# A change to a kernel

A Trainium2 kernel in raw Bass. Each change is traced through the code before it is run; then its result is given, and at the end why.

## The inputs

From the reference program:

~~~python
kernel_name = 'mk_xattn_ffn_d4_seqx_r4_09db22'
~~~

The reference program's inputs, by name, type and shape:

~~~text
x: float32 [4, 512, 256]
ctx_1024: float32 [4, 64, 256]
L0_xattn_Wq: float32 [256, 256]
L0_xattn_bq: float32 [256]
L0_xattn_Wkv: float32 [256, 512]
L0_xattn_bkv: float32 [512]
L0_xattn_Wo: float32 [256, 256]
L0_xattn_bo: float32 [256]
L0_ffn_router_w: float32 [256, 8]
L0_ffn_gate_proj: float32 [8, 256, 704]
L0_ffn_up_proj: float32 [8, 256, 704]
L0_ffn_down_proj: float32 [8, 704, 256]
L1_xattn_fm_w: float32 [16, 16]
L1_xattn_fm_b: float32 [16]
L1_xattn_fc_w: float32 [256, 512]
L1_xattn_fc_b: float32 [256]
L1_ffn_w_ln1: float32 [256]
L1_ffn_w_ln2: float32 [256]
L1_ffn_W_kvd: float32 [256, 64]
L1_ffn_W_qd: float32 [256, 64]
L1_ffn_W_ku: float32 [64, 128]
L1_ffn_W_qu: float32 [64, 128]
L1_ffn_W_vu: float32 [64, 256]
L1_ffn_W_ropeq: float32 [64, 128]
L1_ffn_W_ropek: float32 [256, 128]
L1_ffn_W_o: float32 [256, 256]
L1_ffn_Wg_s: float32 [256, 256]
L1_ffn_Wu_s: float32 [256, 256]
L1_ffn_Wd_s: float32 [256, 256]
L1_ffn_Wg_r: float32 [7, 256, 256]
L1_ffn_Wu_r: float32 [7, 256, 256]
L1_ffn_Wd_r: float32 [7, 256, 256]
L1_ffn_W_router: float32 [256, 7]
L1_ffn_routing_bias: float32 [7]
L2_ffn_w_gate: float32 [704, 256]
L2_ffn_w_up: float32 [704, 256]
L2_ffn_w_down: float32 [256, 704]
L3_xattn_w_q: float32 [256, 256]
L3_xattn_b_q: float32 [256]
L3_xattn_w_k: float32 [256, 256]
L3_xattn_b_k: float32 [256]
L3_xattn_w_v: float32 [256, 256]
L3_xattn_b_v: float32 [256]
L3_xattn_w_o: float32 [256, 256]
L3_xattn_b_o: float32 [256]
L3_ffn_Wg: float32 [256, 8]
L3_ffn_W1: float32 [8, 256, 512]
L3_ffn_W2: float32 [8, 256, 512]
L3_ffn_W3: float32 [8, 512, 256]
~~~

## The kernel

This version passes the check below. Parts that the changes do not touch are left out, as marked.

~~~python
from contextlib import ExitStack
import numpy as np
import concourse.bass as bass
from concourse import mybir
ALU = mybir.AluOpType
ACT = mybir.ActivationFunctionType
F32 = mybir.dt.float32
BF16 = mybir.dt.bfloat16
I32 = mybir.dt.int32
U32 = mybir.dt.uint32
AX_X = mybir.AxisListType.X
P = 128
B, S, D = 4, 512, 256
T = B * S // P
TB = S // P
KC = D // P
L = 64
H, HD = 16, 16
HC = H // KC
SCALE = HD ** -0.5
LAT = 64
HH = HD // 2
NE = 8
TOP = 2
LN_EPS, RMS_EPS, L2_EPS = 1e-5, 1e-5, 1e-12
ROUTED = (TOP * B * S + NE * (P - 1)) // P
SLOTS = ROUTED * P
NEG = -1.0e30
FP4_BLOCK = 16
CONST = {}
def _constants():
    p = np.arange(P)
    parts = {
        "ident": np.eye(P),
        "before": (p[:, None] < p[None, :]),
        "ones": np.ones((P, P)),
        "causal": np.where(p[:, None] >= p[None, :], 0.0, NEG),
        "head8": (p[:, None] // HD == np.arange(HC)[None, :]),
        "head4": (p[:, None] % (P // 2) // HD == np.arange(HC // 2)[None, :]),
        "parity": (p[:, None] // L == np.arange(2)[None, :]),
        "side": (p[:, None] % (2 * HD) // HD == np.arange(2)[None, :]),
# ... lines 42 to 47 stand in the diff
        "tri8": np.tile((np.arange(NE)[None, :] < np.arange(NE)[:, None]).ravel(), (P, 1)),
        "iota128": np.tile(np.arange(P), (P, 1)),
        "tiles": np.tile(np.arange(T), (P, 1)),
        "place": p[:, None],
        "iota64": np.tile(np.arange(L), (P, 1)),
    }
    r = p // H
    inv = np.float32(1.0) / np.float32(10000.0) ** (np.arange(0, HH, 2, dtype=np.float32) / np.float32(HH))
    freqs = np.arange(S, dtype=np.float32)[None, :] * inv[r % (HH // 2)][:, None].astype(np.float32)
    parts["cos"] = np.cos(freqs)
    parts["sin"] = np.sin(freqs)
    at = 0
    for k, v in parts.items():
        CONST[k] = (at, at + v.shape[1])
        at += v.shape[1]
    return np.concatenate([np.asarray(v, np.float32) for v in parts.values()], axis=1)
def positive(n):
    return not isinstance(n, int) or n > 0
def within(n, count):
    return n if isinstance(n, int) else n.with_bounds(min_val=0, max_val=count - 1)
class Semaphores:
    def __init__(self, nc, stage, tag):
        self.nc, self.tag, self.made = nc, tag, []
# ... lines 71 to 78 left out
def bcast(ap, axis, n):
    ap = ap.unsqueeze(axis)
    shape = list(ap.shape)
    shape[axis] = n
    return ap.broadcast_to(shape)
# ... lines 84 to 87 left out
def build(nc, ctx, ins, out):
    def sb(name, shape, dt=F32):
        return ctx.enter_context(nc.sbuf_tensor(name, shape, dt))
    consts = sb("consts", [P, ins["consts"].shape[1]])
    def const(k):
        return consts[:, CONST[k][0]:CONST[k][1]]
    ident, ones = const("ident"), const("ones")
# ... lines 95 to 102 left out
    ident_h = sb("ident_h", [P, P], BF16)
    causal_h = sb("causal_h", [P, P], BF16)
    before_h, ones_h = sb("before_h", [P, P], BF16), sb("ones_h", [P, P], BF16)
    x_rows = nc.dram_tensor("x_rows", [B * S, D], F32, kind="Internal").ap()
# ... lines 107 to 131 left out
    def spread(name, n):
        t = sb(f"s_{name}", [P, n])
        loads.append((t[:], ins[name].partition_broadcast(P)))
        return t
    first_weights = sb("first_weights", [P, 10 * D])
    def first_matrix(name, at, n_out):
        t = first_weights[:, at:at + KC * n_out].rearrange("p (k n) -> p k n", k=KC)
# ... lines 139 to 155 left out
    w.ku, w.qu, w.vu = rows("L1_ffn_W_ku", LAT, H * HH), rows("L1_ffn_W_qu", LAT, H * HH), rows("L1_ffn_W_vu", LAT, D)
# ... lines 157 to 159 left out
    for h in range(HC):
        at = h % 4 * 2 * HD + h // 4 * HD
# ... lines 162 to 169 left out
    with ExitStack() as st:
# ... lines 171 to 174 left out
        tp = st.enter_context(nc.psum_tensor("ctx_tp", [P, KC, B * L], F32))
        ctx_load = st.enter_context(nc.sbuf_tensor("ctx_load", [P, B * L // P, D], F32))
        with nc.Block() as block:
# ... lines 178 to 191 left out
            def _(dve):
                dve.wait_ge(loaded, 16 * FIRST)
                nc.vector.tensor_tensor(w.fm[:].rearrange("p (h d) -> p h d", d=HD), bcast(fm_rows[:], 1, HC),
                                        bcast(const("head8"), 2, HD), ALU.mult).then_inc(made, 1)
                nc.vector.tensor_copy(ident_h[:], ident).then_inc(prep, 1)
                nc.vector.tensor_copy(causal_h[:], const("causal")).then_inc(prep, 1)
                nc.vector.tensor_copy(before_h[:], const("before")).then_inc(prep, 1)
# ... lines 199 to 205 left out
                nc.vector.tensor_copy(ctxT[:].rearrange("p k b l -> p k (b l)"), tp[:]).then_inc(prep, 1)
# ... lines 207 to 216 left out
    def normalise(tag, x, xn, rms_weight=None, router=None, stats=None, stats_of_xn=None, arriving=None):
        with ExitStack() as st:
            sem = Semaphores(nc, st, tag)
            tmp = lambda n, s: st.enter_context(nc.sbuf_tensor(f"{tag}_{n}", s, F32))
            stats_done, step, rooted, xn_ready, turned, copied = (sem(n) for n in (
# ... lines 222 to 225 left out
            tp = [st.enter_context(nc.psum_tensor(f"{tag}_tp{j}", [P, KC, P], F32)) for j in range(4)]
# ... lines 227 to 231 left out
            with nc.Block() as block:
# ... lines 233 to 237 left out
                def _(dve):
# ... lines 239 to 263 left out
                    nc.vector.reciprocal(rstd[:], root[:]).then_inc(step, 1)
# ... lines 265 to 316 left out
    def cross_attention(tag, wq, wk, wv, wo, bq, bk, bv, bo, features=False, loads=()):
        SG = 2 if features else 1
        VD = HD * SG
        OC = H * VD // P
        PAIRS = H // 2
        QC, HQ = KC * SG, HC // SG
        with ExitStack() as st:
            sem = Semaphores(nc, st, tag)
            tmp = lambda n, s: st.enter_context(nc.sbuf_tensor(f"{tag}_{n}", s, F32))
            ps = lambda n, s: st.enter_context(nc.psum_tensor(f"{tag}_{n}", s, F32))
            kd = tmp("kd", [P, B, QC, HQ, L])
            vd = tmp("vd", [P, B, PAIRS, 2, VD])
            sc = [ps(f"sc{j}", [P, KC, HC * L]) for j in range(2)]
            ob = [ps(f"ob{j}", [P, H * VD]) for j in range(2)]
            qb, yb = ps("qb", [P, 4, P]), ps("yb", [P, D])
            prep = st.enter_context(ExitStack())
            tmp_p = lambda n, s: prep.enter_context(nc.sbuf_tensor(f"{tag}_{n}", s, F32))
            kT, vt, vz = tmp_p("kT", [P, QC, B, L]), tmp_p("vt", [P, B, H, VD]), tmp_p("vz", [P, B, D])
            k_made, k_done, k_spread, v_made, v_done, v_exp, v_spread = (sem(n) for n in (
                "kmade", "kdone", "kspread", "vmade", "vdone", "vexp", "vspread"))
            with nc.Block() as block:
# ... lines 338 to 359 left out
                def _(act):
                    if features:
                        act.wait_ge(k_made, 1)
                        for c in range(KC):
                            nc.scalar.activation(kT[:, 2 * c:2 * c + 2].rearrange("p g b l -> p (g b l)"), ob[c][:], ACT.Exp,
                                                 bias=w.fmb_signs[:, 0:1]).then_inc(k_done, 1)
                        for b in range(B):
                            act.wait_ge(v_done, b + 1)
                            for s in range(SG):
                                nc.scalar.activation(vt[:, b, :, s * HD:(s + 1) * HD],
                                                     vz[:, b, :].rearrange("p (h d) -> p h d", d=HD), ACT.Exp,
                                                     scale=(1.0, -1.0)[s]).then_inc(v_exp, 1)
# ... lines 372 to 412 left out
            pr = [tmp(f"pr{j}", [P, H, L]) for j in range(2)]
            pT, ho, hoT = tmp("pT", [P, PAIRS, P]), tmp("ho", [P, H, VD]), tmp("hoT", [P, OC, P])
            mx, sm = tmp("mx", [P, H]), tmp("sm", [P, H])
            rs = [tmp(f"rs{j}", [P, H]) for j in range(2)]
            q_made, q_done, sc_made, max_done, less_done, exp_done, sum_done, rec_done, pt_made, pt_half, o_made, \
                o_done, ot_made, ot_done, y_made, added = (sem(n) for n in (
# ... lines 419 to 421 left out
            with nc.Block() as block:
# ... lines 423 to 429 left out
                def _(pe):
# ... lines 431 to 466 left out
                    def values(t, j, b):
                        for half in range(2):
                            pe.wait_ge(pt_half, t * 2 + half + 1)
                            for r in range(half * 4, half * 4 + 4):
                                last = nc.tensor.matmul(ob[j][:, r * 2 * VD:(r + 1) * 2 * VD], pT[:, r, :],
                                                        vd[:, b, r].rearrange("p a d -> p (a d)"), start=True, stop=True)
                        last.then_inc(o_made, 1)
# ... lines 474 to 514 left out
                    def copy_outputs(t, j):
                        act.wait_ge(ot_made, t + 1)
                        nc.scalar.copy(hoT[:].rearrange("p c q -> p (c q)"), ob[j][:]).then_inc(ot_done, 1)
# ... lines 518 to 557 left out
                    def divide(t, j):
                        dve.wait_ge(rec_done, t + 1)
                        dve.wait_ge(o_made, t + 1)
                        nc.vector.tensor_tensor(ho[:], ob[j][:].rearrange("p (h d) -> p h d", d=VD),
                                                bcast(rs[j][:], 2, VD), ALU.mult).then_inc(o_done, 1)
# ... lines 563 to 593 left out
    def cross_attention_turned(tag, wq, wk, wv, wo, bq, bk, bv, bo, loads=()):
        ROWS = 4
        R = P // ROWS
        UT = 2
        U = UT * P
        UNITS = T // UT
        PER_B = S // U
        PAIRS = H // 2
        assert R == 2 * HD and P == 2 * L
        with ExitStack() as st:
            sem = Semaphores(nc, st, tag)
            tmp = lambda n, s: st.enter_context(nc.sbuf_tensor(f"{tag}_{n}", s, F32))
            ps = lambda n, s: st.enter_context(nc.psum_tensor(f"{tag}_{n}", s, F32))
# ... lines 607 to 609 left out
            nm = tmp("nm", [P, UT, P])
            bank = [ps(f"sc{r}", [P, 2, U]) for r in range(ROWS)]
            qb, ob, rb = (ps(n, [P, KC, U]) for n in ("qb", "ob", "rb"))
# ... lines 613 to 615 left out
            tmp_p = lambda n, s: prep.enter_context(nc.sbuf_tensor(f"{tag}_{n}", s, F32))
# ... lines 617 to 650 left out
                            nc.vector.tensor_tensor(kd[:, b, g], bcast(kT[:, g, b, :], 1, 2), bcast(const("side"), 2, L), ALU.mult)
# ... lines 652 to 657 left out
            nmT, pT, hoT = tmp("nmT", [P, U]), tmp("pT", [P, ROWS, KC, U]), tmp("hoT", [P, KC, U])
            ho, rc = tmp("ho", [P, KC, U]), tmp("rc", [P, P])
            q_made, q_done, s_made, max_done, nm_turned, nm_copied, st_made, exp_done, o_made, o_copied, sums_made, rec_done, \
                rec_spread, o_done, y_made, added = (sem(n) for n in (
                    "q", "qd", "s", "max", "nt", "nc", "st", "exp", "o", "oc", "sum", "rec", "spread", "od", "y", "added"))
            tile = lambda r: slice(r * R, (r + 1) * R)
            with nc.Block() as block:
# ... lines 665 to 671 left out
                def _(pe):
# ... lines 673 to 711 left out
                    def values(u):
                        pe.wait_ge(exp_done, (u + 1) * ROWS)
                        pe.wait_ge(nm_copied, min(u + 2, UNITS))
                        if u >= 1:
                            pe.wait_ge(o_copied, u)
                        for g in range(KC):
                            for r in range(ROWS):
                                last = nc.tensor.matmul(ob[tile(r), g, :], vd[:, u // PER_B, g * ROWS + r].rearrange("p a d -> p (a d)"),
                                                        pT[:, r, g, :], start=True, stop=True)
                        last.then_inc(o_made, 1)
                        if u >= 1:
                            pe.wait_ge(o_done, u)
                        for v in range(UT * KC):
                            t, g = v // KC, v % KC
                            for r in range(ROWS):
                                last = nc.tensor.matmul(rb[tile(r), 0, 0:P], sum_to[:, v, :], pT[:, r, g, t * P:(t + 1) * P],
                                                        start=(v == 0), stop=(v == UT * KC - 1))
                        last.then_inc(sums_made, 1)
                    def spread(u):
                        pe.wait_ge(rec_done, u + 1)
                        for v in range(UT * KC):
                            t, g = v // KC, v % KC
                            for r in range(ROWS):
                                last = nc.tensor.matmul(rb[tile(r), g, t * P:(t + 1) * P], spread_to[tile(r), v, :], rc[tile(r), :],
                                                        start=True, stop=True)
                        last.then_inc(rec_spread, 1)
# ... lines 738 to 768 left out
                def _(act):
# ... lines 770 to 776 left out
                    def copy_maxima(u):
                        act.wait_ge(nm_turned, u + 1)
                        nc.scalar.copy(nmT[:], ob[:, 0, :]).then_inc(nm_copied, 1)
                    def copy_outputs(u):
                        act.wait_ge(o_made, u + 1)
                        if u >= 1:
                            act.wait_ge(o_done, u)
                        nc.scalar.copy(ho[:], ob[:]).then_inc(o_copied, 1)
                    def exponentials(u):
                        if u >= 1:
                            act.wait_ge(sums_made, u)
                        for r in range(ROWS):
                            act.wait_ge(st_made, u * ROWS + r + 1)
                            nc.scalar.activation(pT[:, r], bank[r][:], ACT.Exp).then_inc(exp_done, 1)
# ... lines 791 to 804 left out
                def _(dve):
                    def maxima(u):
                        if u >= 1:
                            dve.wait_ge(nm_turned, u)
                        for r in range(ROWS):
                            dve.wait_ge(s_made, u * ROWS + r + 1)
                            nc.vector.tensor_reduce(nm[:, :, r * R:r * R + 2 * KC],
                                                    bank[r][:].rearrange("p t (h l) -> p t h l", l=L), AX_X, ALU.max,
                                                    negate=True).then_inc(max_done, 1)
                    def invert(u):
                        dve.wait_ge(sums_made, u + 1)
                        nc.vector.reciprocal(rc[:], rb[:, 0, 0:P]).then_inc(rec_done, 1)
                    def divide(u):
                        dve.wait_ge(rec_spread, u + 1)
                        dve.wait_ge(o_copied, u + 1)
                        if u >= 1:
                            dve.wait_ge(y_made, u)
                        nc.vector.tensor_tensor(hoT[:], rb[:], ho[:], ALU.mult).then_inc(o_done, 1)
                    def add(u):
                        dve.wait_ge(y_made, u + 1)
# ... lines 825 to 846 left out
    def latent_attention(tag, x):
# ... lines 848 to 850 left out
        with ExitStack() as st:
            sem = Semaphores(nc, st, tag)
            tmp = lambda n, s: st.enter_context(nc.sbuf_tensor(f"{tag}_{n}", s, F32))
            ps = lambda n, s: st.enter_context(nc.psum_tensor(f"{tag}_{n}", s, F32))
# ... lines 855 to 858 left out
            def load_stacks(sp, o):
                for n, order in enumerate((K_PARTS, Q_PARTS)):
                    for g, part in enumerate(order):
                        sp.dma_start(stack[n][g * HD:(g + 1) * HD, (o % 2) * HC:(o % 2 + 1) * HC, :],
                                     parts[n, part, o // KC, :, o % KC * HC:(o % KC + 1) * HC, :]).then_inc(stack_in, 16)
# ... lines 864 to 874 left out
            with ExitStack() as s2:
                sem2 = Semaphores(nc, s2, f"{tag}p")
                ps2 = lambda n, s: s2.enter_context(nc.psum_tensor(f"{tag}p_{n}", s, F32))
                tmp2 = lambda n, s: s2.enter_context(nc.sbuf_tensor(f"{tag}p_{n}", s, F32))
# ... lines 879 to 882 left out
                split_step = sem2("split_step")
                split_done = [sem2(f"split_{n}") for n in "kq"]
                stored = [[sem2(f"stored_{n}{j}") for j in range(2)] for n in "kq"]
# ... lines 886 to 888 left out
                lat_made, lat_done, kx_made, kr_made, qx_made, qr_made, plain_made, cos_k, sin_k, cos_q, sin_q, k_done, \
                    q_done, v_made, v_done = (sem2(n) for n in ("lat", "latd", "kx", "kr", "qx", "qr", "pl", "ck", "sk", "cq",
                                                                "sq", "k", "q", "v", "vd"))
                PLAIN, ROPE = 0, 1
                with nc.Block() as block:
                    @block.tensor
                    def _(pe):
# ... lines 896 to 927 left out
                        with pe.Fori(1, B) as b:
# ... lines 929 to 931 left out
                    def _(act):
                        with act.Fori(0, B) as b:
                            for n in range(2):
                                act.wait_ge(lat_made, b * 2 + n + 1)
                                nc.scalar.copy(lat[n][:], lp[n][0:LAT, :]).then_inc(lat_done, 1)
                            act.wait_ge(v_made, b + 1)
                            nc.scalar.copy(va[:, bass.ts(b, TB), :, :].rearrange("p t h d -> p t (h d)"), vp[:])\
                                .then_inc(v_done, 1)
                    @block.vector
                    def _(dve):
                        def rotate(b):
                            dve.wait_ge(kx_made, b + 1)
                            nc.vector.tensor_tensor(t1[0], pa[0][:], const("cos"), ALU.mult).then_inc(cos_k, 1)
                            dve.wait_ge(kr_made, b + 1)
                            nc.vector.tensor_tensor(t2[0], pr_[0][:], const("sin"), ALU.mult).then_inc(sin_k, 1)
                            dve.wait_ge(qx_made, b + 1)
                            nc.vector.tensor_tensor(t1[1], pa[1][:], const("cos"), ALU.mult).then_inc(cos_q, 1)
                            dve.wait_ge(qr_made, b + 1)
                            nc.vector.tensor_tensor(t2[1], pr_[1][:], const("sin"), ALU.mult).then_inc(sin_q, 1)
# ... lines 951 to 976 left out
                        with dve.Fori(0, B) as b:
# ... lines 978 to 981 left out
                    def _(pool):
                        with pool.Fori(0, B) as b:
                            for n, (both, done) in enumerate(((sin_k, k_done), (sin_q, q_done))):
# ... lines 985 to 994 left out
                            for n in range(2):
                                sp.wait_ge(split_done[n], o + 2)
                                sp.dma_start(rows[n, o], split[n][:, o % 2, :, :]).then_inc(stored[n][o % 2], 16)
                            if o == 3:
                                for n in range(2):
                                    for kind in range(2):
                                        sp.wait_ge(stored[n][kind], 32)
                                load_stacks(sp, 0)
                        for n in range(2):
                            for kind in range(2):
                                sp.wait_ge(stored[n][kind], 16 * (B + 1))
            weights.close()
            yT = xnT
            SIDE = 4
            TILE = P // SIDE
            assert HC == 2 * SIDE and TILE == 2 * HD
            BLOCKS = TB * (TB + 1) // 2
            room = xn[:].rearrange("p t d -> p (t d)")
            pr = room[:, 0:2 * BLOCKS * P].rearrange("p (j c) -> p j c", j=2)
            vz = room[:, 2 * BLOCKS * P:2 * BLOCKS * P + TB * HC * TILE].rearrange("p (k h c) -> p k h c", k=TB, h=HC)
            with ExitStack() as s2:
                sem2 = Semaphores(nc, s2, f"{tag}a")
                ps2 = lambda n, s: s2.enter_context(nc.psum_tensor(f"{tag}a_{n}", s, F32))
# ... lines 1018 to 1092 stand in the diff
                                if not (first and h == 0):
                                    act.wait_ge(t_made, n * 3)
# ... lines 1095 to 1190 stand in the diff
                        chunk(0, first=True)
                        with pe.Fori(1, CHUNKS - 1) as o:
# ... lines 1193 to 1198 stand in the diff
            sem = Semaphores(nc, st, tag)
            BANKS = 4
            op = [st.enter_context(nc.psum_tensor(f"{tag}_op{j}", [P, D], F32)) for j in range(BANKS)]
            made, added = sem("made"), sem("added")
            with nc.Block() as block:
                @block.tensor
                def _(pe):
                    for t in range(T):
                        if t >= BANKS:
                            pe.wait_ge(added, t - BANKS + 1)
                        for k in range(KC):
                            last = nc.tensor.matmul(op[t % BANKS][:], yT[:, k, t * P:(t + 1) * P], wo[:, k, :], start=(k == 0),
                                                    stop=(k == KC - 1))
                        last.then_inc(made, 1)
                @block.vector
                def _(dve):
                    for t in range(T):
                        dve.wait_ge(made, t + 1)
                        nc.vector.tensor_tensor(x[:, t, :], op[t % BANKS][:], x[:, t, :], ALU.add).then_inc(added, 1)
                        if t:
                            dve.wait_ge(added, t)
                            nc.vector.bn_stats(st6[:, t - 1, :], x[:, t - 1, :])
                    dve.wait_ge(added, T)
                    nc.vector.bn_stats(st6[:, T - 1, :], x[:, T - 1, :])
    def experts(tag, layer, x, wr, w_gate, w_up, w_down, F, rms_weight=None, shared=None, bias=None, outer=None,
# ... lines 1224 to 1228 left out
        with ExitStack() as st:
# ... lines 1230 to 1234 left out
            with ExitStack() as s2:
                lp = s2.enter_context(nc.psum_tensor(f"{tag}_lp", [P, T, NE], F32))
                normalise(f"{tag}n", x, xn, rms_weight, (lp, wr, E), st6)
                route(tag, lp, E, wt, slot, owner, token, bias, x, outer)
# ... lines 1239 to 1241 left out
            with ExitStack() as s2:
# ... lines 1243 to 1248 left out
                with nc.Block() as block:
                    if beside is not None:
# ... lines 1251 to 1254 left out
                        def _(act):
                            beside.copy(act)
                    @block.gpsimd
                    def _(pool):
                        if beside is not None:
                            beside.clear(pool)
                        for n in range(T * TOP):
                            if n >= RING:
                                pool.wait_ge(used, n - RING + 1)
                            pool.indirect_dma_start(got[:, n % RING, :], None, y_slots[0:NB * P, :], bass.IndirectOffsetOnAxis(
# ... lines 1265 to 1284 left out
    def shared_expert(tag, w_gate, w_up, w_down, F, into):
        FC = F // P
        with ExitStack() as st:
            sem = Semaphores(nc, st, tag)
            tmp = lambda n, s: st.enter_context(nc.sbuf_tensor(f"{tag}_{n}", s, F32))
            ps = lambda n, s: st.enter_context(nc.psum_tensor(f"{tag}_{n}", s, F32))
# ... lines 1291 to 1293 left out
            loaded, gate_made, up_made, sg_done, h_done, y_made, added = (sem(n) for n in (
                "loaded", "gate", "up", "sg", "h", "y", "added"))
            with nc.Block() as block:
# ... lines 1297 to 1301 left out
                def _(pe):
# ... lines 1303 to 1315 left out
                    def down(b):
                        pe.wait_ge(h_done, b + 1)
                        for g in range(2):
                            if b:
                                pe.wait_ge(added, b * 2 + g - 1)
                            for t in range(2):
                                for f in range(FC):
                                    at = (g * 2 + t) * P
                                    last = nc.tensor.matmul(yp[g][:, t, :], hT[b % 2][:, f, at:at + P], wd[:, f, :],
                                                            start=(f == 0), stop=(f == FC - 1))
                            last.then_inc(y_made, 1)
# ... lines 1327 to 1343 left out
                def _(dve):
                    def hidden(b):
                        dve.wait_ge(sg_done, b + 1)
                        dve.wait_ge(up_made, b + 1)
                        if b >= 2:
                            dve.wait_ge(y_made, b * 2 - 2)
# ... lines 1350 to 1352 left out
                    def add(b):
                        for g in range(2):
                            dve.wait_ge(y_made, b * 2 + g + 1)
# ... lines 1356 to 1362 left out
    def route(tag, lp, E, wt, slot, owner, token, bias, x, outer):
        NB = ROUTED
        with ExitStack() as st:
            sem = Semaphores(nc, st, f"{tag}r")
            tmp = lambda n, s, dt=F32: st.enter_context(nc.sbuf_tensor(f"{tag}r_{n}", s, dt))
            ps = lambda n, s: st.enter_context(nc.psum_tensor(f"{tag}r_{n}", s, F32))
# ... lines 1369 to 1373 left out
            cnt, over, nb, part, first = tmp("cnt", [P, NE]), tmp("over", [P, NE, T]), tmp("nb", [P, NE]), \
# ... lines 1375 to 1377 left out
            rank, count = ps("rank", [P, T, NE]), ps("count", [P, NE])
            place_i, place, at_i, at = ([tmp(f"{n}{k}", [P, T], dt) for k in range(TOP)] for n, dt in (
# ... lines 1380 to 1386 left out
            lg_done, prob_done, max_done, idx_done, step, ranked, counted, weighed = (sem(n) for n in (
                "lgd", "prob", "max", "idx", "step", "rank", "count", "wt"))
            with nc.Block() as block:
# ... lines 1390 to 1419 left out
                def _(act):
# ... lines 1421 to 1423 left out
                    else:
                        act.wait_ge(weighed, 1)
                        for k in range(TOP):
                            nc.scalar.activation(wt[k][:], diff[:], ACT.Sigmoid, scale=(1.0, -1.0)[k]).then_inc(weighed, 1)
                @block.vector
                def _(dve):
                    if E < NE:
                        nc.vector.memset(lg[:], NEG).then_inc(lg_done, 1)
                    if bias is not None:
                        nc.vector.tensor_tensor(lb[:, :, 0:E], lp[:, :, 0:E], bcast(bias[:], 1, T), ALU.add).then_inc(lg_done, 1)
# ... lines 1434 to 1437 left out
                    for t in range(T):
                        nc.vector.max(m8[:, t, :], lg[:, t, :]).then_inc(max_done, 1)
# ... lines 1440 to 1519 left out
    def blocks(tag, w_gate, w_up, w_down, F, NB, experts_n, owner, token):
# ... lines 1521 to 1526 left out
        with ExitStack() as st:
            sem = Semaphores(nc, st, f"{tag}b")
            tmp = lambda n, s: st.enter_context(nc.sbuf_tensor(f"{tag}b_{n}", s, F32))
            ps = lambda n, s: st.enter_context(nc.psum_tensor(f"{tag}b_{n}", s, F32))
# ... lines 1531 to 1542 left out
            before = list(blocks_before)
            blocks_before[0] += NB // 2 + 1
            blocks_before[1] += NB // 2
            x_turned, x_copied, gate_made, up_made, sg_done, h_done, y_made, y_copied = (
# ... lines 1547 to 1704 left out
    def nearest_context(tag):
        with ExitStack() as st:
            sem = Semaphores(nc, st, tag)
            tmp = lambda n, s, dt=F32: st.enter_context(nc.sbuf_tensor(f"{tag}_{n}", s, dt))
            ps = lambda n, s: st.enter_context(nc.psum_tensor(f"{tag}_{n}", s, F32))
# ... lines 1710 to 1822 left out
        for dst, src, n, (am, sc, rc, a, mg), result, before in jobs:
# ... lines 1824 to 1827 left out
        for am, sc, rc, a, mg, src, dst, result, before in parts:
            nc.vector.tensor_reduce(am, src, AX_X, ALU.max, apply_absolute_value=True).then_inc(done, 1)
        for j, (am, sc, rc, a, mg, src, dst, result, before) in enumerate(parts):
            after(j, 1)
            nc.vector.tensor_scalar(rc, am, SIXTH_UP, 1e-12, ALU.mult, ALU.max).then_inc(done, 1)
        for am, sc, rc, a, mg, src, dst, result, before in parts:
# ... lines 1834 to 1836 left out
        for j, (am, sc, rc, a, mg, src, dst, result, before) in enumerate(parts):
            after(j, 2)
            nc.vector.reciprocal(rc, rc).then_inc(done, 1)
        for j, (am, sc, rc, a, mg, src, dst, result, before) in enumerate(parts):
            after(j, 4)
            nc.vector.tensor_tensor(v3(a), src, bcast(rc, 2, FP4_BLOCK), ALU.mult).then_inc(done, 1)
        for j, (am, sc, rc, a, mg, src, dst, result, before) in enumerate(parts):
            after(j, 5)
            nc.vector.tensor_scalar(mg.bitcast(U32), a.bitcast(U32), EXPONENT, None, ALU.bitwise_and).then_inc(done, 1)
        for j, (am, sc, rc, a, mg, src, dst, result, before) in enumerate(parts):
            after(j, 6)
            nc.vector.tensor_scalar(mg, mg, 1.0, HALVES_OF_ONE, ALU.max, ALU.mult).then_inc(done, 1)
        for j, (am, sc, rc, a, mg, src, dst, result, before) in enumerate(parts):
            after(j, 7)
            nc.vector.tensor_tensor(a, a, mg, ALU.add).then_inc(done, 1)
        for j, (am, sc, rc, a, mg, src, dst, result, before) in enumerate(parts):
            after(j, 8)
            nc.vector.tensor_tensor(a, a, mg, ALU.subtract).then_inc(done, 1)
        for j, (am, sc, rc, a, mg, src, dst, result, before) in enumerate(parts):
# ... lines 1856 to 1859 left out
        dst, src, n, (am, sc, rc, a, mg), result, before = job
# ... lines 1861 to 1882 left out
                sem(n) for n in ("clr", "ld", "q", "qd", "t", "tc"))
# ... lines 1884 to 1932 left out
        def copy(self, act):
            for n, (m, parts, dst) in enumerate(self.stage_jobs()):
                act.wait_ge(self.turned, n + 1)
                nc.scalar.copy(dst, self.tp[n % 2][0:dst.shape[0], 0:dst.shape[1]]).then_inc(self.copied, 1)
    def fp4_feed_forward(tag, F, weights):
# ... lines 1938 to 1940 left out
        with ExitStack() as st:
            sem = Semaphores(nc, st, tag)
            tmp = lambda n, s: st.enter_context(nc.sbuf_tensor(f"{tag}_{n}", s, F32))
            ps = lambda n, s: st.enter_context(nc.psum_tensor(f"{tag}_{n}", s, F32))
# ... lines 1945 to 2150 left out
~~~

## The check

Each version is built for the chip and then run in the instruction-level simulator with its race detector on. The run must end, and the outputs must be finite and agree with the reference within bounds. A version can fail by a data race, a semaphore race, a deadlock, NaN or inf, wrong values, a read of memory that it has not written, or a refusal by the build. The simulator fills memory that was never written with NaN and refuses most reads of bytes that still belong to an earlier tile.

## Change 1, to the kernel above

~~~diff
--- before.py
+++ after.py
@@ -42,6 +42,10 @@
         "pick": (p[:, None] % (2 * HD) == np.arange(2 * KC)[None, :]),
         "sumto": (np.arange(2 * HD)[None, None, :] % 8 == 2 * np.arange(4)[None, :, None] + p[:, None, None] // L).reshape(P, -1),
         "spread": ((p[:, None, None] % 32) == 2 * np.arange(4)[None, :, None] + np.arange(2 * HD)[None, None, :] // HD).reshape(P, -1),
+        "gather": ((p[:, None, None] % 32 == HD * (np.arange(8)[None, :, None] < 4))
+                   & (np.arange(2 * HD)[None, None, :] % 8 == np.arange(8)[None, :, None])).reshape(P, -1),
+        "expand": ((p[:, None, None] % 32 == np.arange(8)[None, :, None])
+                   & (np.arange(2 * HD)[None, None, :] // HD == np.arange(8)[None, :, None] // 4)).reshape(P, -1),
         "iota8": np.tile(np.arange(NE), (P, 1)),
         "full": np.tile(np.arange(T) * P, (P, 1)),
         "iotab": np.tile(np.arange(ROUTED), (P, 1)),
@@ -1018,75 +1022,92 @@
                 tmp2 = lambda n, s: s2.enter_context(nc.sbuf_tensor(f"{tag}a_{n}", s, F32))
                 of_query = [slice(q * (q + 1) // 2 * P, (q + 1) * (q + 2) // 2 * P) for q in range(TB)]
                 key_at = [sum(TB - j for j in range(k)) for k in range(TB)]
+                ORDER = (3, 1, 2, 0)
                 nm = tmp2("nm", [P, TB])
-                sums, rc = tmp2("sums", [P, 2, TB]), tmp2("rc", [P, 2, TB])
+                rc = tmp2("rc", [P, P])
                 pT4 = tmp2("pT", [P, SIDE, BLOCKS, P])
                 more = first_weights[:].rearrange("p (j c d) -> p j c d", j=2, d=P)
                 pT = [pT4[:, 0], pT4[:, 1], pT4[:, 2], pT4[:, 3], more[:, 0], more[:, 1], pT4[:, 2], pT4[:, 3]]
-                sc = [ps2(f"sc{q}", [P, S]) for q in range(TB)]
+                bank = [ps2(f"sc{n}", [P, S]) for n in range(3)]
+                sc = {3: bank[0][:], 2: bank[1][:, 0:3 * P], 0: bank[1][:, 3 * P:], 1: bank[2][:, 0:2 * P]}
                 GROUPS = [[0], [1], [2, 3]]
                 tp = [ps2(f"tp{n}", [P, TB, P]) for n in range(len(GROUPS))]
-                ob = ps2("ob", [P, S])
-                sc_made, max_done, exp_done, rec_done, scaled, t_made, even_copied, odd_copied, cleared, v_laid, v_used, \
-                    y_copied = (sem2(n) for n in (
-                        "sc", "max", "exp", "rec", "scaled", "t", "tce", "tco", "clr", "vl", "vu", "y"))
+                ob = [ps2(f"ob{n}", [P, S]) for n in range(2)]
+                ho = [const("cos"), const("sin")]
+                gather_to, expand_to = (const(n).rearrange("p (n j c) -> p n j c", n=2, c=TILE) for n in ("gather", "expand"))
+                tile = lambda i: slice(i * TILE, (i + 1) * TILE)
+                sc_made, max_done, exp_done, t_made, cleared, v_laid, v_used, ho_copied, sums_made, rec_done, spread_made, \
+                    scaled, y_made = (sem2(n) for n in (
+                        "sc", "max", "exp", "t", "clr", "vl", "vu", "ho", "sums", "rec", "spread", "scaled", "y"))
+                copied = [sem2(f"tc{g}") for g in range(len(GROUPS))]
                 HEADS, CHUNKS = B * H, B * KC
                 def values_free(o, h):
                     side, i = h // SIDE, h % SIDE
                     return o * 2 + side + (1 if i < 2 else 2)
+                def made_at(n, q):
+                    return n * 3 + {3: 1, 1: 2, 2: 3, 0: 3}[q]
                 with nc.Block() as block:
                     @block.sync
                     def _(sp):
                         for o in range(1, CHUNKS):
                             if o >= 2:
-                                sp.wait_ge(sc_made, (o - 1) * HC * TB)
+                                sp.wait_ge(sc_made, (o - 1) * HC * 3)
                             sp.wait_ge(stack_in, o * STACKED)
                             load_stacks(sp, o)
                     @block.vector
                     def _(dve):
                         def maxima(n):
-                            for m, q in enumerate(reversed(range(TB))):
-                                dve.wait_ge(sc_made, n * TB + m + 1)
-                                nc.vector.tensor_reduce(nm[:, q:q + 1], sc[q][:, 0:(q + 1) * P], AX_X, ALU.max,
-                                                        negate=True).then_inc(max_done, 1)
-                        def invert(n, j):
-                            for m, q in enumerate(reversed(range(TB))):
-                                dve.wait_ge(exp_done, n * TB + m + 1)
-                                nc.vector.reciprocal(rc[:, j, q:q + 1], sums[:, j, q:q + 1]).then_inc(rec_done, 1)
+                            for q in ORDER:
+                                dve.wait_ge(sc_made, made_at(n, q))
+                                nc.vector.tensor_reduce(nm[:, q:q + 1], sc[q], AX_X, ALU.max, negate=True).then_inc(max_done, 1)
                         def copy(n, o, h):
                             dve.wait_ge(v_used, values_free(o, h))
-                            for g in (2, 1):
-                                dve.wait_ge(t_made, n * 3 + 3 - g)
-                                at = key_at[GROUPS[g][0]]
-                                last = nc.vector.tensor_copy(pT[h][:, at:at + 3, :], tp[g][:, 0:3, :])
-                            last.then_inc(odd_copied, 1)
-                        def chunk(o, last=False):
+                            dve.wait_ge(t_made, n * 3 + 1)
+                            nc.vector.tensor_copy(pT[h][:, key_at[2]:key_at[2] + 3, :], tp[2][:, 0:3, :]).then_inc(copied[2], 1)
+                        def invert(o):
+                            dve.wait_ge(sums_made, o + 1)
+                            nc.vector.reciprocal(rc[:], ob[0][:, 0:P]).then_inc(rec_done, 1)
+                        def divide(o):
+                            dve.wait_ge(spread_made, o + 1)
+                            for side in range(2):
+                                nc.vector.tensor_tensor(ho[side], ob[1 - side][:], ho[side], ALU.mult).then_inc(scaled, 1)
+                        def chunk(o, first=False, last=False):
                             for h in range(HC):
                                 n = o * HC + h
                                 if not (last and h == HC - 1):
                                     maxima(n + 1)
-                                    invert(n + 1, (h + 1) % 2)
                                 copy(n, o, h)
-                        nc.vector.memset(vz, 0.0).then_inc(cleared, 1)
+                                if not first:
+                                    if h == 3:
+                                        invert(o - 1)
+                                    if h == 4:
+                                        divide(o - 1)
+                        nc.vector.memset(vz, 1.0).then_inc(cleared, 1)
                         maxima(0)
-                        invert(0, 0)
-                        with dve.Fori(0, CHUNKS - 1) as o:
+                        chunk(0, first=True)
+                        with dve.Fori(1, CHUNKS - 1) as o:
                             chunk(o)
                         chunk(CHUNKS - 1, last=True)
+                        invert(CHUNKS - 1)
+                        divide(CHUNKS - 1)
                     @block.scalar
                     def _(act):
                         def probabilities(n, j):
-                            for m, q in enumerate(reversed(range(TB))):
-                                act.wait_ge(max_done, n * TB + m + 1)
-                                nc.scalar.activation(pr[:, j, of_query[q]], sc[q][:, 0:(q + 1) * P], ACT.Exp,
-                                                     bias=nm[:, q:q + 1], accum_out=sums[:, j, q:q + 1]).then_inc(exp_done, 1)
+                            for q, reduced in ((3, 1), (1, 2), (2, 4), (0, 4)):
+                                act.wait_ge(max_done, n * TB + reduced)
+                                nc.scalar.activation(pr[:, j, of_query[q]], sc[q], ACT.Exp, bias=nm[:, q:q + 1])\
+                                    .then_inc(exp_done, 1)
                         def copy(n, o, h):
                             act.wait_ge(v_used, values_free(o, h))
-                            act.wait_ge(t_made, n * 3 + 3)
-                            nc.scalar.copy(pT[h][:, 0:TB, :], tp[0][:]).then_inc(even_copied, 1)
-                        def copy_outputs(o, at):
-                            act.wait_ge(v_used, o * 2 + 4)
-                            nc.scalar.copy(yT[:, at[0], at[1]], ob[:]).then_inc(y_copied, 1)
+                            for g, count in ((1, TB - 1), (0, TB)):
+                                act.wait_ge(t_made, n * 3 + 3 - g)
+                                nc.scalar.copy(pT[h][:, key_at[g]:key_at[g] + count, :], tp[g][:, 0:count, :])\
+                                    .then_inc(copied[g], 1)
+                        def copy_outputs(o, side):
+                            act.wait_ge(v_used, o * 2 + 3 + side)
+                            if positive(o):
+                                act.wait_ge(y_made, o)
+                            nc.scalar.copy(ho[side], ob[side][:]).then_inc(ho_copied, 1)
                         def chunk(o, first=False, last=False):
                             for h in range(HC):
                                 n = o * HC + h
@@ -1095,96 +1116,117 @@
                                 if not (last and h == HC - 1):
                                     probabilities(n + 1, (h + 1) % 2)
                                 copy(n, o, h)
-                                if h == 2 and not first:
-                                    before = o - 1
-                                    copy_outputs(before, (before & 1, bass.ts(before >> 1, S)))
+                                if h == 1 and not first:
+                                    copy_outputs(o - 1, 1)
+                                if h == 5:
+                                    copy_outputs(o, 0)
                         act.preload_act_table(ACT.Exp)
                         probabilities(0, 0)
                         chunk(0, first=True)
                         with act.Fori(1, CHUNKS - 1) as o:
                             chunk(o)
                         chunk(CHUNKS - 1, last=True)
-                        copy_outputs(CHUNKS - 1, (KC - 1, slice((B - 1) * S, B * S)))
+                        copy_outputs(CHUNKS - 1, 1)
                     @block.gpsimd
                     def _(pool):
-                        def scale(n, j):
-                            for m, q in enumerate(reversed(range(TB))):
-                                pool.wait_ge(rec_done, n * TB + m + 1)
-                                of = pr[:, j, of_query[q]].unsqueeze(1)
-                                nc.gpsimd.tensor_tensor(of, of, bcast(rc[:, j, q:q + 1], 2, (q + 1) * P), ALU.mult)\
-                                    .then_inc(scaled, 1)
                         def lay_values(o, side):
                             heads = bass.ds((o & 1) * HC + side * SIDE, SIDE)
                             tiles = bass.ts(within(o >> 1, B), TB)
                             nc.gpsimd.tensor_copy(vz[:, :, side * SIDE:(side + 1) * SIDE, side * HD:(side + 1) * HD],
                                                   va[:, tiles, heads, :]).then_inc(v_laid, 1)
+                        def join(o, at):
+                            pool.wait_ge(scaled, o * 2 + 2)
+                            nc.gpsimd.tensor_tensor(yT[:, at[0], at[1]], ho[0], ho[1], ALU.add)\
+                                .then_inc(y_made, 1)
                         def chunk(o, first=False, last=False):
-                            for h in range(HC):
-                                n = o * HC + h
-                                if not (last and h >= HC - 2):
-                                    scale(n + 2, h % 2)
-                                if h == 2 and not first:
-                                    pool.wait_ge(v_used, o * 2 + 2)
-                                    lay_values(o, 1)
-                                if h == HC - 2 and not last:
-                                    pool.wait_ge(v_used, o * 2 + 3)
-                                    lay_values(o + 1, 0)
-                        scale(0, 0)
+                            if not first:
+                                pool.wait_ge(v_used, o * 2 + 2)
+                                lay_values(o, 1)
+                                before = o - 1
+                                join(before, (before & 1, bass.ts(before >> 1, S)))
+                            if not last:
+                                pool.wait_ge(v_used, o * 2 + 3)
+                                lay_values(o + 1, 0)
                         pool.wait_ge(cleared, 1)
                         for side in range(2):
                             lay_values(0, side)
-                        scale(1, 1)
                         chunk(0, first=True)
                         with pool.Fori(1, CHUNKS - 1) as o:
                             chunk(o)
                         chunk(CHUNKS - 1, last=True)
+                        join(CHUNKS - 1, (KC - 1, slice((B - 1) * S, B * S)))
                     @block.tensor
                     def _(pe):
                         def scores(n):
                             pe.wait_ge(stack_in, STACKED)
                             pe.wait_ge(stack_in, (n >> 3) * STACKED + STACKED)
                             of_head = lambda m: stack[m][:, n & 15, :]
-                            for m, q in enumerate(reversed(range(TB))):
+                            for q, freed in ((3, 1), (1, 2), (2, 4), (0, 4)):
                                 if positive(n):
-                                    pe.wait_ge(exp_done, (n - 1) * TB + m + 1)
-                                nc.tensor.matmul(sc[q][:, 0:(q + 1) * P], of_head(1)[:, q * P:(q + 1) * P],
-                                                 of_head(0)[:, 0:(q + 1) * P], start=True, stop=False)
-                                nc.tensor.matmul(sc[q][:, q * P:(q + 1) * P], ident_h[:], causal_h[:], start=False,
-                                                 stop=True).then_inc(sc_made, 1)
+                                    pe.wait_ge(exp_done, (n - 1) * TB + freed)
+                                nc.tensor.matmul(sc[q], of_head(1)[:, q * P:(q + 1) * P], of_head(0)[:, 0:(q + 1) * P],
+                                                 start=True, stop=False)
+                                last = nc.tensor.matmul(sc[q][:, q * P:(q + 1) * P], ident_h[:], causal_h[:], start=False, stop=True)
+                                if q != 2:
+                                    last.then_inc(sc_made, 1)
                         def turn(n, j):
-                            for m, q in enumerate(reversed(range(TB))):
-                                pe.wait_ge(scaled, n * TB + m + 1)
+                            for m, q in enumerate(ORDER):
+                                pe.wait_ge(exp_done, n * TB + m + 1)
                                 for k in reversed(range(q + 1)):
                                     g = min(k, 2)
-                                    if positive(n):
-                                        pe.wait_ge(even_copied if g == 0 else odd_copied, n)
+                                    if positive(n) and m == 0:
+                                        pe.wait_ge(copied[g], n)
                                     at = of_query[q].start + k * P
                                     last = nc.tensor.transpose(tp[g][:, q - k + (TB - 2 if k == TB - 1 else 0), :],
                                                                pr[:, j, at:at + P], ident)
-                                if q <= 2:
-                                    last.then_inc(t_made, 1)
+                                    if (q, k) in ((2, 2), (2, 1), (0, 0)):
+                                        last.then_inc(t_made, 1)
                         def values(o, side):
                             pe.wait_ge(v_laid, o * 2 + side + 1)
-                            pe.wait_ge(even_copied, o * HC + (side + 1) * SIDE)
-                            pe.wait_ge(odd_copied, o * HC + (side + 1) * SIDE)
+                            for g in range(len(GROUPS)):
+                                pe.wait_ge(copied[g], o * HC + (side + 1) * SIDE)
+                            if positive(o):
+                                pe.wait_ge(scaled, o * 2)
                             for k in range(TB):
                                 for i in range(SIDE):
                                     h = side * SIDE + i
-                                    last = nc.tensor.matmul(ob[i * TILE:(i + 1) * TILE, k * P:], vz[:, k, h, :],
+                                    last = nc.tensor.matmul(ob[side][tile(i), k * P:], vz[:, k, h, :],
                                                             pT[h][:, key_at[k]:key_at[k] + TB - k, :],
-                                                            start=(side == 0 and k == 0), stop=(side == 1 and k == TB - 1))
+                                                            start=(k == 0), stop=(k == TB - 1))
                             last.then_inc(v_used, 1)
+                        def gather_sums(o):
+                            for v in range(2 * TB):
+                                side, j = v // TB, v % TB
+                                for i in range(SIDE):
+                                    last = nc.tensor.matmul(ob[0][tile(i), 0:P], gather_to[tile(i), side, j, :],
+                                                            ho[side][tile(i), j * P:(j + 1) * P],
+                                                            start=(v == 0), stop=(v == 2 * TB - 1))
+                            last.then_inc(sums_made, 1)
+                        def spread(o):
+                            for side in range(2):
+                                for j in range(TB):
+                                    for i in range(SIDE):
+                                        last = nc.tensor.matmul(ob[1 - side][tile(i), j * P:(j + 1) * P], expand_to[tile(i), side, j, :],
+                                                                rc[tile(i), :], start=True, stop=True)
+                            last.then_inc(spread_made, 1)
                         def chunk(o, first=False, last=False):
                             for h in range(HC):
                                 n = o * HC + h
                                 if not (last and h == HC - 1):
                                     scores(n + 1)
+                                if h == 3 and not first:
+                                    pe.wait_ge(ho_copied, o * 2)
+                                if h == 4 and not first:
+                                    pe.wait_ge(rec_done, o)
                                 turn(n, h % 2)
-                                if h == 1 and not first:
-                                    values(o - 1, 1)
+                                if not first:
+                                    if h == 1:
+                                        values(o - 1, 1)
+                                    if h == 3:
+                                        gather_sums(o - 1)
+                                    if h == 4:
+                                        spread(o - 1)
                                 if h == SIDE + 1:
-                                    if not first:
-                                        pe.wait_ge(y_copied, o)
                                     values(o, 0)
                         pe.sem_inc(v_used, 2)
                         scores(0)
@@ -1193,6 +1235,10 @@
                             chunk(o)
                         chunk(CHUNKS - 1, last=True)
                         values(CHUNKS - 1, 1)
+                        pe.wait_ge(ho_copied, CHUNKS * 2)
+                        gather_sums(CHUNKS - 1)
+                        pe.wait_ge(rec_done, CHUNKS)
+                        spread(CHUNKS - 1)
             project_tokens(f"{tag}o", yT, w.o1, x)
     def project_tokens(tag, yT, wo, x):
         with ExitStack() as st:
~~~

### Trace

1. Hunks.
- Constants: adds `gather` and `expand`, each [128, 256], which grows `consts` by 2 KiB a partition.
- Allocation: adds `ORDER`, `rc` [P,P] and `ho` (aliasing `cos`/`sin`). The four `sc` banks become three, with q=2 and q=0 sharing `bank[1]`. `ob` becomes two banks. New semaphores, `copied[g]`, `made_at`.
- Sync: the `sc_made` wait counts 3 a head.
- DVE: new `maxima` order, `copy` handles only `tp[2]`, new `invert` and `divide`, `vz` set to 1.0.
- ACT: no `accum_out`, copies `tp[1]` and `tp[0]`, `copy_outputs` writes `ho`.
- Pool: `scale` goes with its `rec_done` waits, `join` is added.
- PE: `scores`, `turn` and `values` are rewritten, `gather_sums` and `spread` are added, the `y_copied` wait goes, a tail is added.

2. Space. PSUM is 3 `bank` + 3 `tp` + 2 `ob` = 8 banks of 2 KiB, as many as the old 4 + 3 + 1. The SBUF total cannot be formed from the printed lines. `rc` now takes 512 B.

3. Shared `bank[1]`. Does q=0's `start=True` spoil q=2? The q=2 group, scores then causal mask, is issued whole first. The Trainium skill, "PSUM — Partial Sum Buffer", says a first matmul clears bits and not data. Counts: `sc_made` rises at q=3, 1, 0, so `made_at` gives 3n+1, 3n+2, 3n+3. DVE reads q=2 only at 3n+3, after the whole bank is written. ACT reads q=2 and q=0 at `max_done` 4n+4, after both reduces. PE rewrites at `exp_done` 4(n-1)+4. No two engines meet in the bank.

4. `nm`. `maxima(n+1)` rewrites `nm[q]` after `made_at(n+1,q)`, and that matmul waited for `exp_done` of head n for the same q (freed 1, 2, 4, 4). The bias read is finished.

5. `tp` and `t_made`. In order 3, 1, 2, 0 the last write of `tp[2]` is (2,2), of `tp[1]` is (2,1), and of `tp[0]` is (0,0). These give 3n+1, 3n+2, 3n+3. DVE waits 3n+1; ACT waits `n*3+3-g`, which is 3n+2 for g=1 and 3n+3 for g=0. At m=0, k=3..0 visits g=2,2,1,0, so each `copied[g] >= n` wait precedes the first rewrite of its own `tp[g]`. `pr[j]` reuse is guarded by the kept `act.wait_ge(t_made, n * 3)`.

6. `v_used` starts at 2. `values(o,0)` brings it to 2o+3 and `values(o,1)` to 2o+4, which matches `o*2+3+side` in `copy_outputs`. `ho_copied` reads 1 after (0,0), 2 after (0,1) in chunk 1, and 2o before `gather_sums(o-1)`.

7. `ob[0]` in chunk o, run for o=1.
- `gather_sums(0)` writes after `ho_copied>=2`.
- `invert(0)` reads after `sums_made>=1`.
- `spread(0)` writes both banks after `rec_done>=1`.
- `divide(0)` reads after `spread_made>=1` and raises `scaled` to 2.
- `values(1,0)` at h=5 waits `scaled >= 2`.

Each handover has a wait.

8. `ob[1]`. Does the wait in `values(o-1,1)` cover it? Its argument is o-1, so it waits `scaled >= 2(o-1)`, which is `divide(o-2)`, the last reader of `ob[1]`. For o=1 no reader exists. The tail `values(7,1)` waits 14, which is `divide(6)`. `spread` overwrites `ob[1]` after the `ho_copied` wait.

9. `ho`. `copy_outputs(o,0)` waits `y_made >= o`, which is `join(o-1)`. That follows `divide(o-1)`, `spread` and `rec_done`, and so the `gather_sums` reads. `copy_outputs(o-1,1)` waits `y_made >= o-1`. `divide` writes `ho` after `spread_made`, behind both copies. In the loop, trip o=1 calls `positive(o-1)` on a register, giving a wait for 0, which is met. `cos` and `sin` are last read in the printed `rotate` of the earlier block. Whether a later layer reads them lies in lines left out; the weights carry the single name `L1_ffn`. `rc` is rewritten by `invert(o)` after `sums_made`, raised by a matmul later than `spread(o-1)`.

10. Deadlock, chunk 1.
- PE h=3 needs `ho_copied>=2`. ACT gives it at h=1 after `values(0,1)`, which needs `v_laid>=2`, `copied>=8` and `scaled>=0`, all earlier.
- DVE h=3 runs `maxima(12)`, `copy(11)`, then `invert(0)`. `copy(11)` needs `v_used >= 4` and `t_made`, both given before `gather_sums`.
- PE h=4 issues `scores(13)`, needing the exponentials of head 12, whose maxima came before `invert`. It then waits `rec_done>=1`.
- PE h=5 `values(1,0)` needs `v_laid>=3`, from pool chunk 0, and `divide(0)`.
- Pool chunk 1: `lay_values(1,1)`, `join(0)`, then `v_used>=5`. ACT h=5 needs `y_made>=1`, given by that join.
- DVE h=6 `copy` waits `values_free(1,6)`=5.

No cycle forms. The tail reaches `ho_copied` 16, `rec_done` 8, `scaled` 16.

11. `vz`. `lay_values(o,1)` waits 2o+2, which is `values(o-1,1)`. `lay_values(o+1,0)` waits 2o+3. `join` writes `yT` from SBUF operands only, legal for GpSimd.

12. Arithmetic. With `vz` at 1.0, side 0 puts values in rows 0-15 of each tile and the sums in rows 16-31; side 1 does the reverse. k=0 with `start=True` covers all 512 columns.
- `gather` index a = side*4+j picks row 16 for a<4 and row 0 otherwise, into columns c%8==a. Every row of `ob[0][:, 0:P]` receives a sum of at least 1, so `rc` is finite.
- `expand` picks row a into columns c//16==side. So `ob[1-side]` holds reciprocals on the value rows and zeros on the sum rows.
- The product with `ho[side]` added in `join` gives the old layout.

13. Row tiles. In `gather_sums` and `spread` both operands start at partition 32i, so four row tiles write one bank back to back. The Trainium skill, "PSUM — Partial Sum Buffer", quotes that different row tiles cannot access one bank at once; its measured error is for one bank and quadrant. Here the output `tile(i)` is quadrant i, each tile keeps its own quadrant, and zero regions are per quadrant, so `start=(v == 0)` clears only its own.

What of the change of tiling? `gather_sums` (row tiles 0-3) and `spread` write the same diagonal positions. `values` uses all 128 rows and is separated from them by the waits of steps 7 and 8. The printed `spread(u)` on `rb[tile(r), ...]` has this diagonal form. The disjoint quadrants are what close the point.

14. DVE neighbours. `divide` takes one PSUM input and one SBUF input. Its two instructions touch different `ho` and banks. DVE reads `ob` while ACT touches `ob` only under `v_used` waits, which lie behind `scaled`. `copy_outputs(o,0)` follows `values(o,0)`, which follows `divide(o-1)`.

A remaining case is `ob[0]` read by ACT at chunk o h=5 against `gather_sums(o)`, closed by `ho_copied >= 2(o+1)`.

15. Weighing. No certain fault follows from the printed lines. The riskiest new access is ACT overwriting `ho[side]` while Pool's `join` reads it, closed by `act.wait_ge(y_made, o)`. Lesser risks are the SBUF growth, the diagonal matmuls into one bank, and the overwritten `cos`/`sin`. The forecast is a pass.

Verdict before the run: it passes the check (chance of passing: 72 in 100).

### Result

The version passed the check. It also gave the right result on a Trainium2 chip.

## Why change 1 passed

A near version failed with a data race:

~~~text
PsumBankConflict: PSUM bank conflict (core 0): Activation READ(l1a_sc1) and the earlier DVE READ(l1a_sc1) both use PSUM bank 1, partitions 0-31, and nothing orders them: the earlier instruction is DVE instruction #789 and engine Activation is only synchronized with DVE instructions through #788.
Prior Instruction I-4534 : DVE TensorReduce wait:S[l1a_sc]>=3 out=[dt.float32@l1a_nm_set:[[4, 128], [1, 1]]] in=[dt.float32@l1a_sc1_set+384:[[512, 128], [1, 128]]] op=AluOpType.max axis=AxisListType.X negate=True  update:S[l1a_max]++1
[cut]
~~~

From that version to this one (the hunks that bear on the fault; 4 others are left out):

~~~diff
--- before.py
+++ after.py
@@ -1094,6 +1094,6 @@
                     def _(act):
                         def probabilities(n, j):
-                            for m, q in enumerate(ORDER):
-                                act.wait_ge(max_done, n * TB + m + 1)
+                            for q, reduced in ((3, 1), (1, 2), (2, 4), (0, 4)):
+                                act.wait_ge(max_done, n * TB + reduced)
                                 nc.scalar.activation(pr[:, j, of_query[q]], sc[q], ACT.Exp, bias=nm[:, q:q + 1])\
                                     .then_inc(exp_done, 1)
~~~

The change places two score tiles in one PSUM bank: `sc[2]` is `bank[1][:, 0:3 * P]` and `sc[0]` is `bank[1][:, 3 * P:]`. The deciding rule is in the Trainium skill, "PSUM — Partial Sum Buffer": two engines on one bank and quadrant collide, read against read included, even on disjoint columns. The message applies the same rule.

DVE reduces in `ORDER = (3, 1, 2, 0)`, so `max_done` reaches 4n+3 after q=2 and 4n+4 after q=0. In the near version (first hunk) ACT waited `n * TB + m + 1`, which is 4n+3 for q=2. Its exponential could then read `l1a_sc1` while DVE reduced q=0 in the same bank. The message fits: I-4534 is the `TensorReduce` of 128 elements at `l1a_sc1_set+384`, which is `sc[0]`, waiting for 3 on `l1a_sc` (n=0), and ACT is synchronized through #788, one short of #789. The ACT instruction is cut from the message, which gives it as a read of `l1a_sc1`; of the two exponentials on that bank only the q=2 one waited for less than 4n+4.

The passing line is `for q, reduced in ((3, 1), (1, 2), (2, 4), (0, 4))`: q=2 waits 4n+4, after both reduces. PE is kept out by the same pairs on `exp_done`, and DVE by `made_at`, 3n+3 for both tiles. No chip run of the near version is shown.

The trace in hindsight. Step 3 decided it: "ACT reads q=2 and q=0 at `max_done` 4n+4, after both reduces" is the wait that the near version lacked. Step 15 named another access, `ho[side]` against `join`, as the riskiest; the near run points at `bank[1]`.

Step 12's "a sum of at least 1, so `rc` is finite" holds, each sum containing exp(0) = 1.

Steps 2 and 9 rested on left-out lines: the SBUF total and later readers of `cos`/`sin`. The pass settles both. The chip run gave right values with the diagonal matmuls of step 13.

To carry over. When two tiles that had their own PSUM banks are packed into one and share a quadrant, recount every cross-engine wait per bank and not per tile: a reader of one tile must be ordered against the other engine's accesses to both, reads included.
